# A change to a kernel

A Trainium2 kernel in Tile. Each change is traced through the code before it is run; then its result is given, and at the end why.

## The inputs

From the reference program:

~~~python
kernel_name = 'mk_adj_resnorm_d2_adj_1024_1dfe27'
def setup_inputs(seed: int = 0):
    np.random.seed(seed)
    _w = jnp.asarray
    def _rec_inputs():
        import jax
        import jax.numpy as jnp
        _gk = jax.random.key(seed)
        x = 7.22e-05 + 1 * jax.random.normal(jax.random.fold_in(_gk, 1), (2708, 1024), jnp.float32)
        _a = jax.random.bernoulli(jax.random.fold_in(_gk, 2), 0.00295421, (2708, 2708))
        _a = jnp.logical_or(_a, jnp.swapaxes(_a, -1, -2))
        _a = jnp.logical_or(_a, jnp.eye(2708, dtype=bool))
        adj = _a.astype(jnp.int32)
        return x, adj
    x, adj = _rec_inputs()
    def _L0_gnn_setup():
        import jax, jax.numpy as jnp
        import numpy as np
        N, D, O = (8192, 1024, 1024)
        key = jax.random.key(seed)
        ks = jax.random.split(key, 6)
        s = 1.0 / np.sqrt(D)
        x = jax.random.normal(ks[0], (N, D), dtype=jnp.float32)
        adj = jax.random.randint(ks[1], (N, N), 0, 2, dtype=jnp.int32)
        Wf = jax.random.normal(ks[2], (D, D), dtype=jnp.float32) * s
        Wg = jax.random.normal(ks[3], (D, D), dtype=jnp.float32) * s
        W = jax.random.normal(ks[4], (D, O), dtype=jnp.float32) * s
        bf = jnp.zeros((D,), dtype=jnp.float32)
        bg = jnp.zeros((D,), dtype=jnp.float32)
        bW = jnp.zeros((O,), dtype=jnp.float32)
        return {'x': x, 'adj': adj, 'Wf': Wf, 'bf': bf, 'Wg': Wg, 'bg': bg, 'W': W, 'bW': bW}
    _L0_gnn_all = _L0_gnn_setup()
    _L0_gnn_in = {k: v for k, v in _L0_gnn_all.items() if k in ('Wf', 'bf', 'Wg', 'bg', 'W', 'bW', )}
    del _L0_gnn_all
    def _L1_gnn_setup():
        import jax, jax.numpy as jnp
        import numpy as np
        N = 8192
        F_IN = 1024
        F_OUT = 1024
        ALPHA = 0.2
        NEG_INF = -9000000000000000.0
        key = jax.random.key(seed)
        k0, k1, k2, k3, k4 = jax.random.split(key, 5)
        input = jax.random.normal(k0, (N, F_IN), dtype=jnp.float32)
        W = jax.random.normal(k1, (F_IN, F_OUT), dtype=jnp.float32) * np.sqrt(2.0 / (F_IN + F_OUT)).astype(np.float32)
        a1 = jax.random.normal(k2, (F_OUT, 1), dtype=jnp.float32) * 0.05
        a2 = jax.random.normal(k3, (F_OUT, 1), dtype=jnp.float32) * 0.05
        adj = jax.random.randint(k4, (N, N), 0, 2, dtype=jnp.int32)
        return {'input': input, 'adj': adj, 'W': W, 'a1': a1, 'a2': a2}
    _L1_gnn_all = _L1_gnn_setup()
    _L1_gnn_in = {k: v for k, v in _L1_gnn_all.items() if k in ('W', 'a1', 'a2', )}
    del _L1_gnn_all
    return {
        "x": x,
        "adj": adj,
        "L0_gnn_Wf": _L0_gnn_in["Wf"],
        "L0_gnn_bf": _L0_gnn_in["bf"],
        "L0_gnn_Wg": _L0_gnn_in["Wg"],
        "L0_gnn_bg": _L0_gnn_in["bg"],
        "L0_gnn_W": _L0_gnn_in["W"],
        "L0_gnn_bW": _L0_gnn_in["bW"],
        "L1_gnn_W": _L1_gnn_in["W"],
        "L1_gnn_a1": _L1_gnn_in["a1"],
        "L1_gnn_a2": _L1_gnn_in["a2"],
    }
~~~

## The kernel

This version passes the check below. Parts that the changes do not touch are left out, as marked.

~~~python
from contextlib import ExitStack
import concourse.bass as bass
import concourse.tile as tile
from concourse import mybir
from concourse.masks import make_identity
from concourse._compat import with_exitstack
F32 = mybir.dt.float32
BF16 = mybir.dt.bfloat16
I32 = mybir.dt.int32
AF = mybir.ActivationFunctionType
ALU = mybir.AluOpType
AX = mybir.AxisListType
# ... lines 13 to 21 left out
        last = n - 128 * (nb - 1 - k) - 112 * k
# ... lines 23 to 25 left out
CAP = 40
NONE = 8192
# ... lines 28 to 45 left out
        self.tc, self.engine, self.last = tc, engine, None
# ... lines 47 to 80 left out
def listed_path(ctx, tc, x, adj, Wf, bf, Wg, bg, W, bW, W1, a1, a2, out):
    nc = tc.nc
    P = 128
    N, D = x.shape
    KC = D // P
    H = D // 512
    TW = D + 4
    NB = (N + P - 1) // P
    nsize = [min(P, N - P * b) for b in range(NB)]
    NG = (N + 31) // 32
    nrows = [32] + [P] * (NB - 1)
    valid = [N - 32 * (NG - 1)] + [P] * (NB - 1)
    start = [0] + [valid[0] + P * b for b in range(NB - 1)]
    groups = [[0]] + [list(range(g, g + 4)) for g in range(1, NG, 4)]
    QT = CAP // 4
    Q = 4
    assert len(TILES) == NG == 4 * NB - 3 and max(TILES) <= QT
    R0, R1 = 20, 33
    covers = lambda r: next(g for g in range(1, NG + 1, 4) if sum(TILES[:g]) >= r)
    NSL0 = covers(R1)
    pe, dve, act, pool, sp = (InOrder(tc, e) for e in (nc.tensor, nc.vector, nc.scalar, nc.gpsimd, nc.sync))
    const = ctx.enter_context(tc.tile_pool(name="const", bufs=1))
    small = ctx.enter_context(tc.tile_pool(name="small", bufs=3))
    dram = ctx.enter_context(tc.tile_pool(name="dram", bufs=1, space=bass.MemoryType.DRAM))
    ps_t = ctx.enter_context(tc.tile_pool(name="ps_t", bufs=2, space=bass.MemoryType.PSUM))
    ps_m = ctx.enter_context(tc.tile_pool(name="ps_m", bufs=2, space=bass.MemoryType.PSUM))
    ps_s = ctx.enter_context(tc.tile_pool(name="ps_s", bufs=1, space=bass.MemoryType.PSUM))
    LD = dram.tile([N * Q, QT], I32, name="LD")
# ... lines 109 to 148 stand in the diff
            in_offset=bass.IndirectOffsetOnAxis(ap=idx, axis=0), bounds_check=rows - 1, oob_is_err=False)
    wm = ctx.enter_context(tc.tile_pool(name="wm", bufs=1))
    M = wm.tile([P, KC, D], F32, name="M")
# ... lines 152 to 197 stand in the diff
            at = 0
            for n, a, b in BLOCKS:
                for k, (g0, g1) in ((0, a), (2, b)):
                    if g1 == g0 + 1:
                        nc.gpsimd.iota(h[:, at:at + n, k:k + 2], pattern=[[2, n], [1, 2]], base=g0,
                                       channel_multiplier=0, allow_small_or_imprecise_dtypes=True)
                    else:
# ... lines 205 to 212 stand in the diff
                    nc.gpsimd.tensor_copy(t, rest)
                    nc.gpsimd.dma_start(dst[i:i + 1], t)
                    if i < 2:
# ... lines 216 to 222 stand in the diff
                order += [(Wf, k)] + ([(Wg, k)] if k >= 4 else [])
            order += [(W1, k) for k in range(KC)]
            loaded = []
            def load_weights(upto):
                while len(loaded) < min(upto, len(order)):
                    w, k = order[len(loaded)]
                    t = stage.tile([P, D], F32, name="rows")
                    act.dma_start(t, w[k * P:(k + 1) * P, :])
                    loaded.append(t)
            at = iter(range(len(order)))
            def turned(dst):
                n = next(at)
                load_weights(n + 3)
                t = loaded[n]
                for k0 in range(0, KC, 4):
                    pt = ps_t.tile([P, 4, P], F32, name="pt")
# ... lines 239 to 352 stand in the diff
                    if r + 1 < CAP // 8:
                        nc.vector.match_replace(flat[:n], top, flat[:n], 0.0)
                j2 = cands.tile([P, CAP], F32, name="j2")
                nc.vector.tensor_scalar(j2[:n], L[:n, b, :], 0.0, 0.0, op0=ALU.is_gt, op1=ALU.add,
                                        accum_out=cnt[:n, b:b + 1])
# ... lines 358 to 440 stand in the diff
            pt = ps_t.tile([P, 4, P], F32, name="pt")
            at = slice(64, 64 + n) if halves and k0 and n < P else slice(0, n)
            for k in range(4):
                pe.transpose(pt[:, k, :n], rows[at, (k0 + k) * P:(k0 + k + 1) * P], ident[at, at])
            pts.append(pt)
        yield
        for k0, pt in zip(range(0, KC, 4), pts):
            if halves and k0 and n == P:
                for a, b in ((0, 64), (64, 0)):
                    act.copy(dst[:, k0:k0 + 4, a:a + 64], pt[:, :, b:b + 64])
            else:
                act.copy(dst[:, k0:k0 + 4, :n], pt[:, :, :n])
    def product(n, xT, w, row=None):
        pm = ps_m.tile([P, H, 512], F32, name="pm")
# ... lines 455 to 461 left out
    def half_product(pm, h, n, xT, w, row=None):
# ... lines 463 to 466 left out
    def two_products(n, xT, w, row=None):
        halves = [ps_m.tile([P, H, 512], F32, name="pm") for h in range(H)]
# ... lines 469 to 474 left out
    def split_product(xT, w, parts, row=None, pm=None):
        pm = ps_m.tile([P, H, 512], F32, name="pm") if pm is None else pm
        for h in range(H):
            c = slice(h * 512, (h + 1) * 512)
            if row is not None:
                pe.matmul(pm[:32, h, :], pick[:, row:row + 1].to_broadcast([P, 32]), rows3[:, c], start=True, stop=False)
            for k in range(KC // Q):
                for p in range(Q):
                    i = p * KC // Q + k
                    pe.matmul(pm[32 * p:32 * p + 32, h, :], xT[:, i, :32], w[:, i, c],
                              start=(k == 0 and (row is None or p > 0)), stop=(k + 1 == KC // Q))
        yield
        act.copy(parts, flat(pm))
        yield
        pm = ps_m.tile([P, H, 512], F32, name="pm")
        for h in range(H):
            pe.matmul(pm[:, h, :], rep, parts[:, h * 512:(h + 1) * 512], start=True, stop=True)
        return pm
# ... lines 493 to 498 left out
    flat = lambda pm: pm.rearrange("p h d -> p (h d)")
# ... lines 500 to 516 left out
        for _ in range(3):
# ... lines 518 to 542 left out
    class Layer:
# ... lines 544 to 592 left out
        def sums(self, u, po, y):
            place = lambda k, h: 32 * ((k + 2 * h) % 4)
            def totals():
                pt = ps_t.tile([P, 4, P], F32, name="pt")
# ... lines 597 to 631 left out
            for h in range(H):
                rows = slice(0, P) if u.G == 4 else slice(place(0, h), place(0, h) + 32)
                c = slice(h * 512, (h + 1) * 512)
                act.activation(y[rows, c], po[rows, h, :], AF.Copy, scale=ri[rows, h:h + 1])
    def masked(u, ks=None):
# ... lines 637 to 641 left out
    class Halves(Layer):
        def soft(self, u, ks):
            k0, n = ks[0], len(ks)
            sc, shape = u.sc[:, k0:k0 + n, :], [P, n, u.T]
# ... lines 646 to 676 left out
        def sums(self, u, po, ks):
# ... lines 678 to 696 left out
        def out(self, u, po, ks, y):
            for rows in self.spans(ks):
                act.activation(y[rows], po[rows], AF.Copy, scale=u.ri[ks[0]][rows])
        def turn(self, y, ks, dst):
            pts = []
            for rows in self.spans(ks):
                pts.append(ps_t.tile([P, 4, P], F32, name="pt"))
                for c in range(4):
                    pe.transpose(pts[-1][:, c, rows], y[rows, c * P:(c + 1) * P], ident[rows, rows])
            yield
            n = 32 * len(ks)
            for h in range(H):
                act.copy(dst[:, 4 * h:4 * h + 4, 32 * ks[0]:32 * ks[0] + n], pts[h % len(pts)][:, :, 64 * h:64 * h + n])
    def load_lists(b):
        for g in groups[b]:
            gather(pool, SL[:, g, :], LD[:, :], idq[:, g:g + 1], N * Q)
    def spread(v, n, name):
        qd = small.tile([P, Q], F32, name=name)
# ... lines 715 to 723 stand in the diff
        seq = [1, 0, *range(2, NB)]
        units = cut(R0, 2, seq)
        lay = Layer(units, [ring], D, x, stp)
        xb, q, qd, F, Fr, xTs, yTs, Wp, y, Z = ({} for _ in range(10))
        def load_x(b):
            xb[b] = xp.tile([P, D], F32, name="xb") if b > 0 else zs[:, :D]
            gather(pool, xb[b][:nrows[b]], x, ids[:nrows[b], b:b + 1])
        def dot(a, v, n, col):
            j = jp.tile([P, D], BF16, name="j")
            dve.scalar_tensor_tensor(j[:n], a, 1.0, v[:n], op0=ALU.mult, op1=ALU.mult, accum_out=col)
        def q_dot(b):
            n = nrows[b]
            qs = small.tile([P, 1], F32, name="qs")
            dot(xb[b][:n], rb, n, qs[:n])
# ... lines 738 to 740 left out
            pt = ps_t.tile([P, 4, P], F32, name="pt")
# ... lines 742 to 745 left out
        def x_turn(b):
            xTs[b] = tp.tile([P, KC, P], F32, name="xT")
            for _ in turn(xb[b], nrows[b], xTs[b]):
                pass
        def f_product(b):
            F[b] = product(nrows[b], xTs.pop(b), M, 0)
        def replicate(b, k):
            Fr[b, k] = frp.tile([P, D], F32, name="Fr")
# ... lines 754 to 767 left out
        def close(b):
            n, m, z = nrows[b], valid[b], Z.pop(b)
            pm = Wp.pop(b)
            def add(h):
# ... lines 772 to 775 left out
            steps = norm(z, n, None if b + 1 < NB else add)
# ... lines 777 to 782 left out
            dot(z[:n, :D], u2b, n, z[:n, D:D + 1])
            dot(z[:n, :D], u1b, n, f1[:n, b:b + 1])
            yield
            if z is not zs:
                pool.memset(z[:, D + 1:], 0.0)
            scatter(T1[:, :], ids[:m, b:b + 1], z[:m])
        def first_gathers(g0, g1):
            at = lay.first[g0]
            dve.tensor_scalar(SL0[:, at:at + g1 - g0], SL[:, g0:g1, :], float(N - 1), None, op0=ALU.min)
            lay.gathers()
        load_x(1)
        load_x(0)
        load_lists(1)
        load_lists(0)
        q_dot(1)
        q_dot(0)
# ... lines 799 to 804 stand in the diff
        lay.most = len(units[0].tiles)
        lay.gathers()
# ... lines 807 to 843 stand in the diff
        dots(units[0], 0, len(units[0].tiles))
        lay.most = len(lay.order)
        for g in range(5, max(g for _, g, _ in lay.order[:lay.count]) + 1, 4):
            first_gathers(g, g + 4)
        soft(units[0])
        for _ in spread2:
            pass
        closing, loaded = iter(()), 3
        for k, u in enumerate(units):
# ... lines 853 to 857 left out
            po = ps_s.tile([P, H, 512], F32, name="po")
            y[b] = yp.tile([P, D], F32, name="y")
# ... lines 860 to 890 left out
                    Wp[back] = whole(split_product(yTs.pop(back)[0], Wt, frp.tile([P, D], F32, name="Fr"), 1))
# ... lines 892 to 903 left out
            yT = tp.tile([P, KC, P], F32, name="xT")
            steps = turn(y[b], nrows[b], yT, halves=True)
# ... lines 906 to 923 left out
        for _ in yTs[b][1]:
            pass
        Wp[b] = two_products(P, yTs.pop(b)[0], Wt, 1)
        for _ in closing:
            pass
        for _ in close(b):
            pass
    with ExitStack() as s1s:
        new_pool = lambda name, bufs: s1s.enter_context(tc.tile_pool(name=name, bufs=bufs))
        tp, yp = (new_pool(n, 2) for n in ("tp1", "yp1"))
# ... lines 934 to 951 left out
        pt = ps_t.tile([P, 4, P], F32, name="pt")
# ... lines 953 to 997 left out
            pt = ps_t.tile([P, 4, P], F32, name="pt")
# ... lines 999 to 1005 left out
        banks = ps_s.tile([P, H, 512], F32, name="po")
# ... lines 1007 to 1009 left out
                pm.append(ps_m.tile([P, H, 512], F32, name="pm"))
# ... lines 1011 to 1019 left out
        for n, (u, ks) in enumerate(parts):
# ... lines 1021 to 1055 left out
        for _ in turn_half(*turning):
            pass
        for _ in closing:
# ... lines 1059 to 1062 left out
        for _ in closing:
            pass
        for _ in close1(b, prod):
# ... lines 1066 to 1083 left out
):
    nc = tc.nc
    P = 128
    N, D = x.shape
    KC = D // P
    H = D // 512
    size = split_nodes(N)
    NB = len(size)
# ... lines 1092 to 1099 left out
    NG = len(groups)
    gw = [sum(size[i] for i in g) for g in groups]
    goff = [off[g[0]] for g in groups]
    const = ctx.enter_context(tc.tile_pool(name="const", bufs=1))
    small = ctx.enter_context(tc.tile_pool(name="small", bufs=2))
    dram = ctx.enter_context(tc.tile_pool(name="dram", bufs=1, space=bass.MemoryType.DRAM))
    ps_m = ctx.enter_context(tc.tile_pool(name="ps_m", bufs=2, space=bass.MemoryType.PSUM))
    ps_t = ctx.enter_context(tc.tile_pool(name="ps_t", bufs=2, space=bass.MemoryType.PSUM))
    ps_o = ctx.enter_context(tc.tile_pool(name="ps_o", bufs=2, space=bass.MemoryType.PSUM))
# ... lines 1109 to 1112 left out
    G = const.tile([P, KC * N], F32, name="G")
    gT = G.rearrange("p (k n) -> p k n", k=KC)
    ident = const.tile([P, P], F32, name="ident")
# ... lines 1116 to 1120 left out
    f1 = const.tile([P, NB], F32, name="f1")
    f2 = const.tile([P, NB], F32, name="f2")
    turn = [0]
# ... lines 1124 to 1131 left out
            pt = ps_t.tile([P, 4, P], F32, name="pt")
# ... lines 1133 to 1135 left out
    with tc.tile_pool(name="wring", bufs=8) as wring, tc.tile_pool(name="bwp", bufs=1) as bwp:
# ... lines 1137 to 1154 left out
                pm = ps_m.tile([P, 512], F32, name="pm")
# ... lines 1156 to 1189 left out
                pm = ps_m.tile([P, 512], F32, name="pm")
# ... lines 1191 to 1200 left out
            po = ps_o.tile([P, H, 512], F32, name="po")
# ... lines 1202 to 1219 left out
        t = att.tile([P, 512], I32, name="adj")
# ... lines 1221 to 1230 left out
        po = ps_o.tile([P, H, 512], F32, name="po")
        def turn_group(q):
            pt = ps_t.tile([P, 4, P], F32, name="pt")
# ... lines 1234 to 1256 left out
        rows = slice(off[i], off[i] + n)
# ... lines 1258 to 1284 left out
            pm = ps_m.tile([P, 512], F32, name="pm")
# ... lines 1286 to 1314 left out
        po = attend(i, hooks)
# ... lines 1316 to 1325 left out
        po = ps_o.tile([P, H, 512], F32, name="po")
# ... lines 1327 to 1335 left out
        pt = ps_t.tile([P, 4, P], F32, name="pt")
# ... lines 1337 to 1356 left out
        po = attend(i, hooks)
# ... lines 1358 to 1361 left out
def kernel(**inputs):
# ... lines 1363 to 1369 left out
    for name in _INS:
        a = _np.ascontiguousarray(inputs[name])
        arrays[f"in_{name}_dram"] = a
        args.append(nc.dram_tensor(f"in_{name}_dram", a.shape, _mybir.dt.from_np(a.dtype), kind="ExternalInput").ap())
    for i, (shape, dtype) in enumerate(_OUTS):
        dt = _mybir.dt.from_np(_np.dtype(dtype))
        args.append(nc.dram_tensor(f"out_{i}_dram", shape, dt, kind="ExternalOutput").ap())
# ... lines 1377 to 1381 left out
~~~

## The check

Each version is built for the chip and then run in the instruction-level simulator with its race detector on. The run must end, and the outputs must be finite and agree with the reference within bounds. A version can fail by a data race, a semaphore race, a deadlock, NaN or inf, wrong values, a read of memory that it has not written, or a refusal by the build. The simulator fills memory that was never written with NaN and refuses most reads of bytes that still belong to an earlier tile. Tile gives a tile its slot at its first write; tiles of one tag take their slots in the order in which the code first writes them, while other ready work may be reordered; a deadlock over slots is found when the kernel is built. The race detector takes semaphore waits and drains, with what follows from them, as order. Queue order serves between TensorE's matmuls and transposes, except in the row-tile case below; on another engine it does not order a compute instruction's write after an earlier compute instruction's read, whatever the distance. It also counts as data races, when nothing orders them, two engines on one PSUM bank and 32-partition quadrant, reads included; two matmuls from different row tiles of one tiling mode into one bank and quadrant; and two Pool instructions in which different Q7 cores both read or both write the same 16 partitions, the cores being counted from each operand's start partition. A wait on an engine's compute instruction covers its earlier compute instructions. Most reads of SBUF or PSUM bytes last written under another tensor's name are refused, padding included.

## Change 1, to the kernel above

~~~diff
--- before.py
+++ after.py
@@ -109,40 +109,40 @@
     T1 = dram.tile([N, TW], F32, name="T1")
     X1S = dram.tile([N, D], F32, name="X1S")
     ident = const.tile([P, P], F32, name="ident")
-    make_identity(nc, ident)
     ones = const.tile([P, 1], F32, name="ones")
-    nc.gpsimd.memset(ones, 1.0)
     pick = const.tile([P, 2], BF16, name="pick")
-    nc.gpsimd.memset(pick, 0.0)
-    nc.gpsimd.memset(pick[0:3, 0:1], 1.0)
-    nc.gpsimd.memset(pick[32:35, 1:2], 1.0)
     stack = const.tile([P, 32], F32, name="stack")
     rep = const.tile([P, Q, 32], F32, name="rep")
     quad = const.tile([P, Q], F32, name="quad")
-    nc.gpsimd.memset(quad, 0.0)
-    for q in range(Q):
-        rows = slice(32 * q, 32 * q + 32)
-        nc.gpsimd.tensor_copy(stack[rows], ident[rows, rows])
-        nc.gpsimd.memset(quad[rows, q:q + 1], 1.0)
-    for q in range(Q):
-        nc.gpsimd.tensor_copy(rep[:, q, :], stack)
-    rep = rep.rearrange("p q i -> p (q i)")
     SL = const.tile([P, NG, QT], I32, name="SL")
     SL0 = const.tile([P, NSL0, QT], I32, name="SL0")
     ids = const.tile([P, NB], I32, name="ids")
-    nc.gpsimd.memset(ids[:, 0:1], 0)
     idq = const.tile([P, NG], I32, name="idq")
     flag = const.tile([1, 1], I32, name="flag")
     bad = const.tile([P, 4], F32, name="bad")
     f1 = const.tile([P, NB], F32, name="f1")
-    nc.gpsimd.memset(f1, 0.0)
     s0 = const.tile([P, 1], F32, name="s0")
+    cols = const.tile([P, 4, KC], F32, name="cols")
+    bgc, bfc, ac = cols[:, 0, :], cols[:, 1, :], cols[:, 2:4, :]
     rows3 = const.tile([P, D], BF16, name="rows3")
-    nc.gpsimd.memset(rows3, 0.0)
     c3, b3 = rows3[0:3], rows3[32:35]
     scores = [const.tile([P, Q, QT], F32, name=f"scores{i}") for i in range(2)]
-    for t in scores:
-        nc.gpsimd.memset(t, 0.0)
+    def constants():
+        nc.gpsimd.memset(ones, 1.0)
+        nc.gpsimd.memset(pick, 0.0)
+        nc.gpsimd.memset(pick[0:3, 0:1], 1.0)
+        nc.gpsimd.memset(pick[32:35, 1:2], 1.0)
+        nc.gpsimd.memset(quad, 0.0)
+        for q in range(Q):
+            rows = slice(32 * q, 32 * q + 32)
+            nc.gpsimd.tensor_copy(stack[rows], ident[rows, rows])
+            nc.gpsimd.memset(quad[rows, q:q + 1], 1.0)
+        for q in range(Q):
+            nc.gpsimd.tensor_copy(rep[:, q, :], stack)
+        nc.gpsimd.memset(ids[:, 0:1], 0)
+        nc.gpsimd.memset(f1, 0.0)
+        for t in scores:
+            nc.gpsimd.memset(t, 0.0)
     def gather(engine, dst, table, idx, rows=N):
         engine.indirect_dma_start(
             out=dst, out_offset=None, in_=table,
@@ -152,46 +152,70 @@
     rb = wm.tile([P, D], F32, name="rb")
     u1b = wm.tile([P, D], F32, name="u1b")
     u2b = wm.tile([P, D], F32, name="u2b")
+    s0s = ExitStack()
+    Wt = s0s.enter_context(tc.tile_pool(name="w0", bufs=1, side="right")).tile([P, KC, D], F32, name="Wt")
+    def u_product(h):
+        half = slice(h * 512, (h + 1) * 512)
+        pm = ps_m.tile([P, H, 512], F32, name="pm")
+        for i in range(KC):
+            for j in range(2):
+                pe.matmul(pm[64 * j:64 * j + 64, 0, :], ac[:, j, i:i + 1].to_broadcast([P, 64]),
+                          Wt[:, i, half], start=(i == 0), stop=(i == KC - 1))
+        def take():
+            for j, u in enumerate((u1b, u2b)):
+                mine, other = 64 * j, 64 - 64 * j
+                act.copy(u[mine:mine + 64, half], pm[mine:mine + 64, 0, :])
+                for q in (0, 32):
+                    act.copy(u[other + q:other + q + 32, half], pm[mine + q:mine + q + 32, 0, :])
+        return take
     NSEG, SEG = 20, 136
     NCL = QT + 1
     with tc.tile_pool(name="pre", bufs=1) as pre:
         iota = pre.tile([P, N], F32, name="iota")
         nc.gpsimd.iota(iota, pattern=[[-1, N]], base=NONE, channel_multiplier=0,
                        allow_small_or_imprecise_dtypes=True)
+        PART = 5 * SEG
+        last = N - P * (NB - 1)
+        assert last <= 32 and Q * PART >= N
+        far = pre.tile([P, 1], F32, name="far")
+        for q in range(Q):
+            nc.gpsimd.memset(far[32 * q:32 * q + 32], -float(PART * q))
+        make_identity(nc, ident)
         L = pre.tile([P, NB, CAP], F32, name="L")
         PL = pre.tile([P, NB, Q, QT], I32, name="PL")
         tot = pre.tile([P, NB], F32, name="tot")
+        tot2 = pre.tile([P, 1], F32, name="tot2")
         cnt = pre.tile([P, NB], F32, name="cnt")
         cls = pre.tile([P, NB], F32, name="cls")
         for t in (tot, cnt, cls):
             nc.vector.memset(t, -1.0)
         nc.vector.memset(L[:, NB - 1, :], 0.0)
+        nc.vector.memset(rows3, 0.0)
         none = pre.tile([P, 1], F32, name="none")
         nc.gpsimd.memset(none, float(NONE))
-        def ramp(name, count, step, base, dtype=F32, part=0):
-            t = pre.tile([P, count], dtype, name=name)
-            nc.gpsimd.iota(t, pattern=[[step, count]], base=base, channel_multiplier=part,
-                           allow_small_or_imprecise_dtypes=True)
-            return t
-        fours = ramp("fours", QT, 4, 0)
-        classes = ramp("classes", NCL, 1, 0)
-        lows = ramp("lows", 32, 1, 0)
+        fours = pre.tile([P, QT], F32, name="fours")
+        classes = pre.tile([P, NCL], F32, name="classes")
+        lows = pre.tile([P, 32], F32, name="lows")
         highs = pre.tile([P, NG], F32, name="highs")
-        rows512 = ramp("rows512", NB, 512, 0)
-        part4 = ramp("part4", 1, 0, 0, part=4)
+        rows512 = pre.tile([P, NB], F32, name="rows512")
+        part4 = pre.tile([P, 1], F32, name="part4")
         lower = pre.tile([P, P], BF16, name="lower")
-        nc.gpsimd.memset(lower, 1.0)
-        nc.gpsimd.affine_select(lower, lower, pattern=[[1, P]], compare_op=ALU.is_gt, fill=0.0,
-                                base=0, channel_multiplier=-1)
         early = pre.tile([P, NB, NB], F32, name="early")
-        nc.gpsimd.memset(early, 1.0)
-        nc.gpsimd.affine_select(early, early, pattern=[[1, NB], [-1, NB]], compare_op=ALU.is_gt, fill=0.0,
-                                base=0, channel_multiplier=0)
         onesb = pre.tile([P, P], BF16, name="onesb")
-        nc.gpsimd.memset(onesb, 1.0)
         qcol = pre.tile([P, 1], F32, name="qcol")
-        for q in range(Q):
-            nc.gpsimd.memset(qcol[32 * q:32 * q + 32], float(q))
+        def ramps():
+            for t, step, part in ((fours, 4, 0), (classes, 1, 0), (lows, 1, 0), (rows512, 512, 0), (part4, 0, 4)):
+                nc.gpsimd.iota(t, pattern=[[step, t.shape[1]]], base=0, channel_multiplier=part,
+                               allow_small_or_imprecise_dtypes=True)
+            nc.gpsimd.memset(lower, 1.0)
+            nc.gpsimd.affine_select(lower, lower, pattern=[[1, P]], compare_op=ALU.is_gt, fill=0.0,
+                                    base=0, channel_multiplier=-1)
+            nc.gpsimd.memset(early, 1.0)
+            nc.gpsimd.affine_select(early, early, pattern=[[1, NB], [-1, NB]], compare_op=ALU.is_gt, fill=0.0,
+                                    base=0, channel_multiplier=0)
+            nc.gpsimd.memset(onesb, 1.0)
+            for q in range(Q):
+                nc.gpsimd.memset(qcol[32 * q:32 * q + 32], float(q))
         def fill_highs():
             nc.gpsimd.memset(highs[:, 0:1], float(GROUPS[0]))
             h = highs[:, 1:].rearrange("p (b k) -> p b k", k=4)
@@ -205,8 +229,69 @@
                         for i, g in enumerate((g0, g1)):
                             nc.gpsimd.memset(h[:, at:at + 1, k + i:k + i + 1], float(g))
                 at += n
-        with tc.tile_pool(name="adjp", bufs=3) as adjp, tc.tile_pool(name="cands", bufs=2) as cands, \
-                tc.tile_pool(name="wt", bufs=1) as wt, tc.tile_pool(name="stage", bufs=3) as stage:
+        bc = lambda t, k, shape: t.unsqueeze(k).to_broadcast(shape)
+        def ranks():
+            eq = pre.tile([P, NB, NCL], F32, name="eq")
+            gt = pre.tile([P, NB, NCL], F32, name="gt")
+            nc.vector.tensor_tensor(eq, bc(cls, 2, [P, NB, NCL]), bc(classes, 1, [P, NB, NCL]), op=ALU.is_equal)
+            nc.vector.tensor_tensor(gt, bc(cls, 2, [P, NB, NCL]), bc(classes, 1, [P, NB, NCL]), op=ALU.is_gt)
+            sumb = pre.tile([P, 2, NCL], BF16, name="sumb")
+            with nc.allow_low_precision("sums of up to 22"):
+                nc.vector.tensor_reduce(sumb[:, 0, :], eq.rearrange("p b e -> p e b"), AX.X, ALU.add)
+                nc.vector.tensor_reduce(sumb[:, 1, :], gt.rearrange("p b e -> p e b"), AX.X, ALU.add)
+            pt = ps_t.tile([P, 4, P], F32, name="pt")
+            pe.matmul(pt[:, 0, :NCL], lower, sumb[:, 0, :], start=True, stop=False)
+            pe.matmul(pt[:, 0, :NCL], onesb, sumb[:, 1, :], start=False, stop=True)
+            same = pre.tile([P, NB, NB], F32, name="same")
+            nc.vector.tensor_tensor(same, bc(cls, 2, [P, NB, NB]), bc(cls, 1, [P, NB, NB]), op=ALU.is_equal)
+            nc.vector.tensor_mul(same, same, early)
+            rank = pre.tile([P, 2, NB], F32, name="rank")
+            nc.vector.tensor_reduce(rank[:, 0, :], same, AX.X, ALU.add)
+            nc.vector.tensor_tensor(eq, eq, bc(pt[:, 0, :NCL], 1, [P, NB, NCL]), op=ALU.mult)
+            nc.vector.tensor_reduce(rank[:, 1, :], eq, AX.X, ALU.add)
+            ranki = pre.tile([P, NB], I32, name="ranki")
+            nc.vector.tensor_add(ranki, rank[:, 0, :], rank[:, 1, :])
+            hl = pre.tile([P, 2, NB], I32, name="hl")
+            nc.vector.tensor_scalar(hl[:, 0, :], ranki, 5, None, op0=ALU.logical_shift_right)
+            nc.vector.tensor_scalar(hl[:, 1, :], ranki, 31, None, op0=ALU.bitwise_and)
+            hlf = pre.tile([P, 2, NB], F32, name="hlf")
+            nc.vector.tensor_copy(hlf, hl)
+            low = pre.tile([P, NB, 32], F32, name="low")
+            nc.vector.tensor_tensor(low, bc(hlf[:, 1, :], 2, [P, NB, 32]), bc(lows, 1, [P, NB, 32]), op=ALU.is_equal)
+            low4 = pre.tile([P, NB, 2, 32], BF16, name="low4")
+            act.activation(low4[:, :, 0, :], low, AF.Copy, scale=part4)
+            nc.vector.tensor_tensor(low4[:, :, 1, :], low, bc(rows512, 2, [P, NB, 32]), op=ALU.mult)
+            hot = pre.tile([P, NB, NG], BF16, name="hot")
+            for b0, b1 in ((0, NB // 2), (NB // 2, NB)):
+                shape = [P, b1 - b0, NG]
+                nc.vector.tensor_tensor(hot[:, b0:b1], bc(hlf[:, 0, b0:b1], 2, shape), bc(highs, 1, shape),
+                                        op=ALU.is_equal)
+            yield
+            pt = ps_t.tile([P, 4, P], F32, name="pt")
+            for b in range(NB):
+                n = nsize[b]
+                pe.matmul(pt[:64, 0, :NG], low4[:n, b].rearrange("p j i -> p (j i)"), hot[:n, b, :],
+                                 start=(b == 0), stop=(b == NB - 1))
+            at64 = pre.tile([64, NG], F32, name="at64")
+            nc.vector.tensor_copy(at64, pt[:64, 0, :NG])
+            pt = ps_t.tile([P, 4, P], F32, name="pt")
+            pe.matmul(pt[:, 0, :NG], rep[:64], at64, start=True, stop=True)
+            nc.vector.tensor_scalar(ids[:32, 0:1], pt[:32, 0, 0:1], 0.25, None, op0=ALU.mult)
+            nc.vector.tensor_scalar(idq, pt[:, 0, :NG], qcol, None, op0=ALU.add)
+            for q in range(Q):
+                rows = slice(32 * q, 32 * q + 32)
+                nc.vector.tensor_scalar(ids[rows, 1:], pt[rows, 0, 1:NG].rearrange("p (b g) -> p g b", g=Q)[:, q, :],
+                                        0.25, None, op0=ALU.mult)
+            t = pre.tile([P, NB], F32, name="badt")
+            nc.vector.scalar_tensor_tensor(t, tot, 1.0, cnt, op0=ALU.mult, op1=ALU.not_equal, accum_out=bad[:, 1:2])
+            t = pre.tile([P, NB], F32, name="badu")
+            nc.vector.tensor_scalar(t, cnt, 0.0, 0.0, op0=ALU.is_equal, op1=ALU.add, accum_out=bad[:, 2:3])
+            t = pre.tile([P, NB], F32, name="badv")
+            nc.vector.tensor_scalar(t, L[:, :, 0], float(NONE), 0.0, op0=ALU.is_gt, op1=ALU.add,
+                                    accum_out=bad[:, 3:4])
+            yield
+        with tc.tile_pool(name="cands", bufs=2) as cands, tc.tile_pool(name="stage", bufs=3) as stage, \
+                tc.tile_pool(name="adjp", bufs=3) as adjp, tc.tile_pool(name="wt", bufs=1) as wt:
             def row_parts(rest, dst):
                 for i in range(3):
                     t = pre.tile([1, 512], BF16, name="part", bufs=2)
@@ -216,7 +301,6 @@
                         nxt = pre.tile([1, 512], F32, name="rest", bufs=3)
                         nc.gpsimd.tensor_tensor(nxt, rest, t, op=ALU.subtract)
                         rest = nxt
-            WfT = wt.tile([P, KC, D], F32, name="WfT")
             half_tile = lambda: wt.tile([P, KC, 512], F32, name="halfT", bufs=2)
             order = [(Wg, k) for k in range(4)]
             for k in range(KC):
@@ -239,114 +323,78 @@
                     for i in range(4):
                         pe.transpose(pt[:, i, :], t[:, (k0 + i) * P:(k0 + i + 1) * P], ident)
                     act.copy(dst[:, k0:k0 + 4, :], pt)
+            late, WgT = [], {}
+            def m_product(k, h):
+                pm = ps_m.tile([P, H, 512], F32, name="pm")
+                for i in range(KC):
+                    if i == KC // 2:
+                        yield 2
+                    pe.matmul(pm[:, 0, :], Wt[:, i, k * P:(k + 1) * P], WgT[h][:, i, :],
+                              start=(i == 0), stop=(i == KC - 1))
+                late.append(lambda: act.copy(M[:, k, h * 512:(h + 1) * 512], pm[:, 0, :]))
+                yield 2
+            def c_product(h):
+                half = slice(h * 512, (h + 1) * 512)
+                pm = ps_m.tile([P, H, 512], F32, name="pm")
+                for i in range(KC):
+                    if i == KC // 2:
+                        yield 2
+                    pe.matmul(pm[0:64, 0, :], bfc[:, i:i + 1].to_broadcast([P, 64]), WgT[h][:, i, :],
+                              start=(i == 0), stop=(i == KC - 1))
+                    pe.matmul(pm[64:128, 0, :], bgc[:, i:i + 1].to_broadcast([P, 64]),
+                              Wt[:, i, half], start=(i == 0), stop=(i == KC - 1))
+                def take():
+                    crow = pre.tile([1, 512], F32, name="rest", bufs=3)
+                    act.copy(crow, pm[0:1, 0, :])
+                    act.copy(rb[64:128, half], pm[64:128, 0, :])
+                    for q in range(2):
+                        act.copy(rb[32 * q:32 * q + 32, half], pm[64 + 32 * q:96 + 32 * q, 0, :])
+                    row_parts(crow, c3[:, half])
+                late.append(take)
+                yield 2
             def weights():
-                late = []
-                def flush():
-                    while late:
-                        late.pop(0)()
-                def m_product(k, h):
-                    pm = ps_m.tile([P, H, 512], F32, name="pm")
-                    for i in range(KC):
-                        pe.matmul(pm[:, 0, :], WfT[:, i, k * P:(k + 1) * P], WgT[h][:, i, :],
-                                  start=(i == 0), stop=(i == KC - 1))
-                    late.append(lambda: act.copy(M[:, k, h * 512:(h + 1) * 512], pm[:, 0, :]))
-                def c_product(h):
-                    half = slice(h * 512, (h + 1) * 512)
-                    pm = ps_m.tile([P, H, 512], F32, name="pm")
-                    for i in range(KC):
-                        pe.matmul(pm[0:64, 0, :], bfc[:, i:i + 1].to_broadcast([P, 64]), WgT[h][:, i, :],
-                                  start=(i == 0), stop=(i == KC - 1))
-                        pe.matmul(pm[64:128, 0, :], bgc[:, i:i + 1].to_broadcast([P, 64]),
-                                  WfT[:, i, half], start=(i == 0), stop=(i == KC - 1))
-                    def take():
-                        crow = pre.tile([1, 512], F32, name="rest", bufs=3)
-                        act.copy(crow, pm[0:1, 0, :])
-                        act.copy(rb[64:128, half], pm[64:128, 0, :])
-                        for q in range(2):
-                            act.copy(rb[32 * q:32 * q + 32, half], pm[64 + 32 * q:96 + 32 * q, 0, :])
-                        row_parts(crow, c3[:, half])
-                    late.append(take)
-                def u_product(h, wT):
-                    half = slice(h * 512, (h + 1) * 512)
-                    pm = ps_m.tile([P, H, 512], F32, name="pm")
-                    for i in range(KC):
-                        for j in range(2):
-                            pe.matmul(pm[64 * j:64 * j + 64, 0, :], ac[:, j, i:i + 1].to_broadcast([P, 64]),
-                                      wT[:, i, :], start=(i == 0), stop=(i == KC - 1))
-                    def take():
-                        for j, u in enumerate((u1b, u2b)):
-                            mine, other = 64 * j, 64 - 64 * j
-                            act.copy(u[mine:mine + 64, half], pm[mine:mine + 64, 0, :])
-                            for q in (0, 32):
-                                act.copy(u[other + q:other + q + 32, half], pm[mine + q:mine + q + 32, 0, :])
-                    late.append(take)
                 four = pre.tile([32, P], F32, name="four")
                 for i, v in enumerate((bg, bf, a1, a2)):
                     act.dma_start(four[8 * i:8 * i + 8], v.rearrange("(k p) -> k p" if i < 2 else "(k p) o -> k (p o)", p=P))
-                cols = pre.tile([P, 4, KC], F32, name="cols")
-                bgc, bfc, ac = cols[:, 0, :], cols[:, 1, :], cols[:, 2:4, :]
-                WgT = {0: half_tile()}
+                WgT[0] = half_tile()
                 for k in range(4):
                     turned(WgT[0][:, :, k * P:(k + 1) * P])
+                    yield 1
                 pt = ps_t.tile([P, 4, P], F32, name="pt")
                 pe.transpose(pt[:, 0, :32], four, ident[:32, :32])
                 act.copy(cols.rearrange("p v k -> p (v k)"), pt[:, 0, :32])
-                yield
                 WgT[1] = half_tile()
                 for k in range(KC):
-                    flush()
-                    turned(WfT[:, :, k * P:(k + 1) * P])
+                    turned(Wt[:, :, k * P:(k + 1) * P])
+                    yield 1
                     if k >= 4:
                         turned(WgT[1][:, :, (k - 4) * P:(k - 3) * P])
-                    m_product(k, 0)
-                    if k in (2, 5):
-                        half = slice(k // 3 * 512, k // 3 * 512 + 512)
-                        brow = pre.tile([1, 512], F32, name="rest", bufs=3)
-                        act.dma_start(brow, bW[half].rearrange("(o d) -> o d", o=1))
-                        row_parts(brow, b3[:, half])
-                    yield
-                flush()
-                c_product(0)
+                        yield 1
+                    yield from m_product(k, 0)
+                for h in range(H):
+                    yield from c_product(h)
                 t = pre.tile([P, KC], F32, name="bfbg")
                 t1 = pre.tile([P, 1], F32, name="bfbg1")
                 nc.vector.scalar_tensor_tensor(t, bfc, 1.0, bgc, op0=ALU.mult, op1=ALU.mult, accum_out=t1)
                 pt = ps_t.tile([P, 4, P], F32, name="pt")
                 pe.matmul(pt[:, 0, 0:1], ones.to_broadcast([P, P]), t1, start=True, stop=True)
                 act.copy(s0, pt[:, 0, 0:1])
-                yield
-                W1T = None
                 for k in range(KC):
-                    flush()
-                    if k >= 4:
-                        W1T = W1T or half_tile()
-                        turned(W1T[:, :, (k - 4) * P:(k - 3) * P])
-                    m_product(k, 1)
-                    yield
-                flush()
-                c_product(1)
-                yield
-                flush()
-                u_product(0, W1T)
-                W1T = half_tile()
-                for k in range(4):
-                    turned(W1T[:, :, k * P:(k + 1) * P])
-                yield
-                flush()
-                u_product(1, W1T)
-                yield
-                flush()
-            def lists(b):
-                n = nsize[b]
-                t = adjp.tile([P, N], I32, name="adj")
-                sp.dma_start(t[:n], adj[b * P:b * P + n, :])
-                k = t.bitcast(F32)
-                act.activation(k[:n], t[:n], AF.Relu, accum_out=tot[:n, b:b + 1])
-                for cut in ([slice(0, 10 * SEG), slice(10 * SEG, N)] if b == 0 else [slice(0, N)]):
-                    nc.gpsimd.tensor_tensor(k[:n, cut], k[:n, cut], iota[:n, cut], op=ALU.mult)
-                cand = cands.tile([P, NSEG, 8], F32, name="cand")
-                for s in range(NSEG):
-                    nc.vector.max(cand[:n, s, :], k[:n, s * SEG:min((s + 1) * SEG, N)])
-                flat = cand.rearrange("p s e -> p (s e)")
+                    yield from m_product(k, 1)
+                    if k == 3:
+                        act.dma_start(u1b[0:1], bW.rearrange("(o d) -> o d", o=1))
+                for k in range(KC):
+                    turned(Wt[:, :, k * P:(k + 1) * P])
+                    yield 1
+            steps, spent = weights(), [0]
+            def work(upto):
+                while spent[0] < upto:
+                    old = list(late)
+                    late.clear()
+                    spent[0] += next(steps, upto)
+                    for take in old:
+                        take()
+            def best(b, n, flat):
                 for r in range(CAP // 8):
                     top = L[:n, b, r * 8:(r + 1) * 8]
                     nc.vector.max(top, flat[:n])
@@ -358,83 +406,78 @@
                 j3 = cands.tile([P, QT], F32, name="j3")
                 nc.vector.tensor_scalar(j3[:n], fours[:n], cnt[:n, b:b + 1], 0.0, op0=ALU.is_lt, op1=ALU.add,
                                         accum_out=cls[:n, b:b + 1])
+            def lists(b):
+                t = adjp.tile([P, N], I32, name="adj")
+                k = t.bitcast(F32)
+                cuts = [slice(0, 10 * SEG), slice(10 * SEG, N)] if b == 0 else [slice(0, N)]
+                for c in cuts:
+                    sp.dma_start(t[:, c], adj[b * P:(b + 1) * P, c])
+                for c, total in zip(cuts, (tot[:, b:b + 1], tot2)):
+                    act.activation(k[:, c], t[:, c], AF.Relu, accum_out=total)
+                for c in cuts:
+                    nc.gpsimd.tensor_tensor(k[:, c], k[:, c], iota[:, c], op=ALU.mult)
+                cand = cands.tile([P, NSEG, 8], F32, name="cand")
+                for s in range(NSEG):
+                    nc.vector.max(cand[:, s, :], k[:, s * SEG:min((s + 1) * SEG, N)])
+                best(b, P, cand.rearrange("p s e -> p (s e)"))
+            def short_lists():
+                t = u2b[:, :PART].bitcast(I32)
+                k, iota4 = u2b[:, :PART], u1b[:, :PART]
+                for q in range(Q):
+                    w = min(PART, N - PART * q)
+                    act.dma_start(t[32 * q:32 * q + last, :w], adj[N - last:N, q * PART:q * PART + w])
+                act.activation(iota4, iota[:, :PART], AF.Identity, bias=far)
+                cand4 = u2b[:, PART + 4 + Q * 40:PART + 4 + Q * 40 + 41]
+                act.activation(k, t, AF.Relu, accum_out=cand4[:, 40:41])
+                nc.gpsimd.tensor_tensor(k, k, iota4, op=ALU.mult)
+                for s in range(5):
+                    nc.vector.max(cand4[:, s * 8:s * 8 + 8], k[:, s * SEG:(s + 1) * SEG])
+                return cand4
+            def short_best(cand4):
+                tots, cand = u2b[:, PART:PART + Q], u2b[:, PART + 4:PART + 4 + Q * 40]
+                for q in range(Q):
+                    rows = slice(32 * q, 32 * q + last)
+                    sp.dma_start(cand[:last, 40 * q:40 * q + 40], cand4[rows, :40])
+                    sp.dma_start(tots[:last, q:q + 1], cand4[rows, 40:41])
+                return cand, tots
+            def short_end(cand, tots):
+                nc.vector.tensor_reduce(tot[:last, NB - 1:NB], tots[:last], AX.X, ALU.add)
+                best(NB - 1, last, cand)
             def keep_lists(b):
                 n = nsize[b]
                 act.activation(PL[:n, b], L[:n, b].rearrange("p (t q) -> p q t", q=Q), AF.Relu,
                                      scale=-1.0, bias=none[:n])
                 act.dma_start(LD.rearrange("(n q) t -> n (q t)", q=Q)[b * P:b * P + n, :],
                                     PL[:n, b].rearrange("p q t -> p (q t)"))
-            steps = weights()
-            for b in range(NB):
+            nc.vector.memset(u2b[:, :PART], 0.0)
+            cand4 = short_lists()
+            load_weights(1)
+            for b in range(NB - 1):
                 lists(b)
-                if b > 2:
-                    keep_lists(b - 3)
+                if b == 0:
+                    constants()
+                if b == 1:
+                    ramps()
+                if b == 2:
+                    tail = short_best(cand4)
+                if b == 3:
+                    short_end(*tail)
+                    nc.vector.tensor_add(tot[:, 0:1], tot[:, 0:1], tot2)
                 if b == 4:
                     fill_highs()
-                if b > 0:
-                    next(steps, None)
-            for b in range(NB - 3, NB):
+                if b > 3:
+                    keep_lists(b - 4)
+                work(4 * b + 6)
+            for b in (*range(NB - 5, NB - 2), NB - 1, NB - 2):
                 keep_lists(b)
-            for _ in steps:
-                pass
-        bc = lambda t, k, shape: t.unsqueeze(k).to_broadcast(shape)
-        eq = pre.tile([P, NB, NCL], F32, name="eq")
-        gt = pre.tile([P, NB, NCL], F32, name="gt")
-        nc.vector.tensor_tensor(eq, bc(cls, 2, [P, NB, NCL]), bc(classes, 1, [P, NB, NCL]), op=ALU.is_equal)
-        nc.vector.tensor_tensor(gt, bc(cls, 2, [P, NB, NCL]), bc(classes, 1, [P, NB, NCL]), op=ALU.is_gt)
-        sumb = pre.tile([P, 2, NCL], BF16, name="sumb")
-        with nc.allow_low_precision("sums of up to 22"):
-            nc.vector.tensor_reduce(sumb[:, 0, :], eq.rearrange("p b e -> p e b"), AX.X, ALU.add)
-            nc.vector.tensor_reduce(sumb[:, 1, :], gt.rearrange("p b e -> p e b"), AX.X, ALU.add)
-        pt = ps_t.tile([P, 4, P], F32, name="pt")
-        pe.matmul(pt[:, 0, :NCL], lower, sumb[:, 0, :], start=True, stop=False)
-        pe.matmul(pt[:, 0, :NCL], onesb, sumb[:, 1, :], start=False, stop=True)
-        same = pre.tile([P, NB, NB], F32, name="same")
-        nc.vector.tensor_tensor(same, bc(cls, 2, [P, NB, NB]), bc(cls, 1, [P, NB, NB]), op=ALU.is_equal)
-        nc.vector.tensor_mul(same, same, early)
-        rank = pre.tile([P, 2, NB], F32, name="rank")
-        nc.vector.tensor_reduce(rank[:, 0, :], same, AX.X, ALU.add)
-        nc.vector.tensor_tensor(eq, eq, bc(pt[:, 0, :NCL], 1, [P, NB, NCL]), op=ALU.mult)
-        nc.vector.tensor_reduce(rank[:, 1, :], eq, AX.X, ALU.add)
-        ranki = pre.tile([P, NB], I32, name="ranki")
-        nc.vector.tensor_add(ranki, rank[:, 0, :], rank[:, 1, :])
-        hl = pre.tile([P, 2, NB], I32, name="hl")
-        nc.vector.tensor_scalar(hl[:, 0, :], ranki, 5, None, op0=ALU.logical_shift_right)
-        nc.vector.tensor_scalar(hl[:, 1, :], ranki, 31, None, op0=ALU.bitwise_and)
-        hlf = pre.tile([P, 2, NB], F32, name="hlf")
-        nc.vector.tensor_copy(hlf, hl)
-        low = pre.tile([P, NB, 32], F32, name="low")
-        nc.vector.tensor_tensor(low, bc(hlf[:, 1, :], 2, [P, NB, 32]), bc(lows, 1, [P, NB, 32]), op=ALU.is_equal)
-        low4 = pre.tile([P, NB, 2, 32], BF16, name="low4")
-        act.activation(low4[:, :, 0, :], low, AF.Copy, scale=part4)
-        nc.vector.tensor_tensor(low4[:, :, 1, :], low, bc(rows512, 2, [P, NB, 32]), op=ALU.mult)
-        hot = pre.tile([P, NB, NG], BF16, name="hot")
-        for b0, b1 in ((0, NB // 2), (NB // 2, NB)):
-            shape = [P, b1 - b0, NG]
-            nc.vector.tensor_tensor(hot[:, b0:b1], bc(hlf[:, 0, b0:b1], 2, shape), bc(highs, 1, shape),
-                                    op=ALU.is_equal)
-        pt = ps_t.tile([P, 4, P], F32, name="pt")
-        for b in range(NB):
-            n = nsize[b]
-            pe.matmul(pt[:64, 0, :NG], low4[:n, b].rearrange("p j i -> p (j i)"), hot[:n, b, :],
-                             start=(b == 0), stop=(b == NB - 1))
-        at64 = pre.tile([64, NG], F32, name="at64")
-        nc.vector.tensor_copy(at64, pt[:64, 0, :NG])
-        pt = ps_t.tile([P, 4, P], F32, name="pt")
-        pe.matmul(pt[:, 0, :NG], rep[:64], at64, start=True, stop=True)
-        nc.vector.tensor_scalar(ids[:32, 0:1], pt[:32, 0, 0:1], 0.25, None, op0=ALU.mult)
-        nc.vector.tensor_scalar(idq, pt[:, 0, :NG], qcol, None, op0=ALU.add)
-        for q in range(Q):
-            rows = slice(32 * q, 32 * q + 32)
-            nc.vector.tensor_scalar(ids[rows, 1:], pt[rows, 0, 1:NG].rearrange("p (b g) -> p g b", g=Q)[:, q, :],
-                                    0.25, None, op0=ALU.mult)
-        t = pre.tile([P, NB], F32, name="badt")
-        nc.vector.scalar_tensor_tensor(t, tot, 1.0, cnt, op0=ALU.mult, op1=ALU.not_equal, accum_out=bad[:, 1:2])
-        t = pre.tile([P, NB], F32, name="badu")
-        nc.vector.tensor_scalar(t, cnt, 0.0, 0.0, op0=ALU.is_equal, op1=ALU.add, accum_out=bad[:, 2:3])
-        t = pre.tile([P, NB], F32, name="badv")
-        nc.vector.tensor_scalar(t, L[:, :, 0], float(NONE), 0.0, op0=ALU.is_gt, op1=ALU.add,
-                                accum_out=bad[:, 3:4])
+            work(89)
+            ranking = ranks()
+            next(ranking)
+            work(94)
+            next(ranking)
+            work(97)
+            for h in range(H):
+                row_parts(u1b[0:1, h * 512:(h + 1) * 512], b3[:, h * 512:(h + 1) * 512])
     def turn(rows, n, dst, halves=False):
         pts = []
         for k0 in range(0, KC, 4):
@@ -715,9 +758,8 @@
         dve.tensor_scalar(qd[:n], quad[:n], v, None, op0=ALU.mult)
         return qd
     ring = ctx.enter_context(tc.tile_pool(name="ring", bufs=1)).tile([P, R0, TW], F32, name="ring")
-    with ExitStack() as s0s:
+    with s0s:
         new_pool = lambda name, bufs: s0s.enter_context(tc.tile_pool(name=name, bufs=bufs))
-        Wt = new_pool("w0", 1).tile([P, KC, D], F32, name="Wt")
         tp, frp = new_pool("tp", 2), new_pool("frp", Q)
         stp, xp, yp, jp = (new_pool(n, 1) for n in ("stp0", "xp", "yp", "jp0"))
         zs = new_pool("zp", 1).tile([P, TW], F32, name="z")
@@ -799,6 +841,7 @@
         lay.most = len(units[0].tiles) // 2
         first_gathers(1, 5)
         x_turn(1)
+        takes = [u_product(0)]
         spread0, spread1 = q_spread(0), q_spread(1)
         next(spread1)
         load_x(2)
@@ -807,37 +850,47 @@
         load_lists(2)
         lay.most += len(units[1].tiles)
         first_gathers(0, 1)
-        x_turn(0)
         halves = two_products(P, xTs.pop(1), M, 0)
+        takes.pop()()
         pool.memset(zs[:, D:], 0.0)
         load_lists(3)
         next(spread0)
         for steps in (spread1, spread0):
             for _ in steps:
                 pass
+        xTs[0] = tp.tile([P, KC, P], F32, name="xT")
+        turn0 = turn(xb[0], nrows[0], xTs[0])
+        next(turn0)
+        for k in range(Q):
+            Fr[1, k] = frp.tile([P, D], F32, name="Fr")
+        def take_half(copy, ks, h):
+            c = slice(h * 512, (h + 1) * 512)
+            for k in ks:
+                for p in range(Q):
+                    copy(Fr[1, k][32 * p:32 * p + 32, c], halves[h][32 * k:32 * k + 32, h, :])
+        take_half(act.copy, (0, 1), 0)
+        take_half(dve.tensor_copy, (2, 3), 0)
+        take_half(act.copy, (0, 1), 1)
+        for _ in turn0:
+            pass
+        small_f = split_product(xTs.pop(0), M, yp.tile([P, D], F32, name="y"), 0,
+                                ps_s.tile([P, H, 512], F32, name="po"))
+        next(small_f)
         xTs[2] = tp.tile([P, KC, P], F32, name="xT")
         turn2 = turn(xb[2], nrows[2], xTs[2])
         next(turn2)
-        small_f = split_product(xTs.pop(0), M, yp.tile([P, D], F32, name="y"), 0,
-                                ps_s.tile([P, H, 512], F32, name="po"))
+        take_half(act.copy, (2, 3), 1)
+        for _ in turn2:
+            pass
         next(small_f)
-        for k in range(Q):
-            Fr[1, k] = frp.tile([P, D], F32, name="Fr")
-        for ks in ((0, 1), (2, 3)):
-            for h in range(H):
-                c = slice(h * 512, (h + 1) * 512)
-                for k in ks:
-                    for p in range(Q):
-                        act.copy(Fr[1, k][32 * p:32 * p + 32, c], halves[h][32 * k:32 * k + 32, h, :])
-            for _ in turn2:
-                pass
-        next(small_f)
+        takes = [u_product(1)]
         q_dot(2)
         load_x(3)
         load_lists(4)
         f_product(2)
         spread2 = q_spread(2)
         next(spread2)
+        takes.pop()()
         Fr[0, 0] = zs[:, :D]
         act.copy(Fr[0, 0], flat(whole(small_f)))
         act.dma_start(Wt, W.rearrange("(k p) d -> p k d", p=P))
~~~

### Trace

1. The hunks, in order.
   - Constants: most Pool memsets and copies move into `constants()`. `cols` moves to `const`, the memset of `rows3` goes to VectorE, and `rep = rep.rearrange(...)` disappears.
   - `pre` setup: `Wt` opens early on the right side in `s0s`. `u_product` is redefined on `Wt`. `far` and `tot2` are new. `fours`, `classes`, `lows`, `rows512`, `part4`, `lower`, `early`, `onesb` and `qcol` are declared only, and written in `ramps()`.
   - Ranking moves into the generator `ranks()`, and the inner pools are reordered.
   - Weights: `WfT` becomes `Wt`, products become generators that yield costs, and `late` is drained by `work`.
   - Lists: `lists` is split, with `best`, `short_lists`, `short_best` and `short_end`. The last block borrows `u1b` and `u2b`. The main loop has a new schedule.
   - Layer 0: `with s0s:`, `u_product(0)` and `u_product(1)` between gathers, and `take_half` copies on ScalarE and VectorE.

2. Constants. `make_identity(nc, ident)` still stands before the loop, so the transposes in `turned` and the copies into `stack` find `ident` written. `ones` is first read by the `s0` product, after spent cost 56, while `constants()` runs at b = 0. `quad`, `pick`, `f1` and `scores` are not read in or before the loop in the printed lines. These close on `if b == 0: constants()`.

3. Does `rep` keep a legal shape? It is now `[P, 4, 32]`, and the printed readers are `pe.matmul(pt[:, 0, :NG], rep[:64], at64, ...)` and `pe.matmul(pm[:, h, :], rep, parts[...])`. The free bytes are contiguous, 4 × 32 = 128 columns, so the data is the same. Whether the builder takes a stationary operand with two free dims is not shown by any printed line, and the Trainium skill does not say. This stays open as a possible refusal and is met only in `ranks()`.

4. Space. `WfT` (32768 B) leaves `wt` and `Wt` (32768 B) is added beside it.
   - `wm` 45056 + `Wt` 32768 + `wt` 32768 + `stage` 12288 + `adjp` 3 × 10848 = 32544 + `cands` about 1728 come to 157152 B.
   - `pre`, padded to 32 B, comes to about 44960 B: `iota` 10848, `L` and `PL` 7040, `rest` and `part` 8192, `hot` 3744, `low` and `low4` 5632, and smaller tiles.
   - `const` is near 8200 B. The sum is about 210300 B of about 212800, plus `small`, whose total cannot be formed.
   - Against the earlier version the same tiles are counted, plus two padded columns, `far` and `tot2`, 64 B. The move shows no new overflow if pools reserve their totals.

5. The short block. `last` = 2708 − 128·21 = 20 and `PART` = 680. For q = 0, `w` = 680; for q = 3, `w` = 2708 − 2040 = 668. `nc.vector.memset(u2b[:, :PART], 0.0)` precedes, so rows 20 to 31 of each quadrant and columns 668 to 679 of q = 3 read zero. `far` makes `iota4` equal to 8192 − 680q − c, the right value. The scratch `cand4` spans columns 844 to 884, `cand` 684 to 843, `tots` 680 to 683, all inside 1024 and disjoint. `short_end` reads only `[:last]`, which the SBUF copies filled. This closes.

6. Totals. At b = 0 the second cut sums into `tot2`, and `nc.vector.tensor_add(tot[:, 0:1], tot[:, 0:1], tot2)` at b = 3 joins it before `badt`. Rows of the last block beyond 20 keep −1 in both `tot` and `cnt`, and so agree.

7. Work counts. Four turns cost 4. Eight rounds of turn plus product cost 8·5 + 4 = 44, giving 48. Two `c_product` calls give 56, eight second-half products 88, and eight turns 96. `work(89)` stops after the first W1 turn, and `work(97)` meets the generator's end through `next(steps, upto)`. Each pending take runs after the next half step, so at most two `pm` tiles are open, which matches `bufs=2`. The third `pm` waits for a copy already written on ScalarE whose own input is complete. No slot cycle appears.

8. Who writes the ramps before their first reads? `classes`, `lows`, `rows512`, `part4`, `lower`, `early`, `onesb` and `qcol` are read in `ranks()`, called after the whole loop, so `ramps()` at b = 1 precedes them. `highs` is filled at b = 4. Those close. `fours` has a different reader, followed next.

9. `fours` is read by `best`: `nc.vector.tensor_scalar(j3[:n], fours[:n], cnt[:n, b:b + 1], 0.0, op0=ALU.is_lt, ...)`. The last line of `lists(b)` is `best(b, P, cand.rearrange("p s e -> p (s e)"))`. The loop by hand:
   - b = 0: `lists(0)` reads `fours`; then `constants()`, which does not write it; then `work(6)`, whose steps do not either.
   - b = 1: `lists(1)` reads `fours` again; only then `if b == 1: ramps()`.
   - b = 2 and later: `fours` holds 0, 4, ..., 36.

   Does anything earlier fill it? The old `fours = ramp("fours", QT, 4, 0)` wrote at the declaration; the new line is the bare `fours = pre.tile([P, QT], F32, name="fours")`. The only iota into it is the first tuple of `ramps()`. The calls before the loop are the memset of `u2b`, `short_lists()` and `load_weights(1)`; none names `fours`.

10. Could reordering rescue it? The read stands ahead of the write in traced order, so the dependency is a write after a read: the iota must stay behind the two reads. There is not even a slot for the tile before its first write. On every schedule blocks 0 and 1 compare against 10 columns of unwritten memory. If the run continued, `is_lt` on NaN would spoil `cls` for 256 nodes, but the illegal read comes first.

11. Remaining places. `bW` lands in `u1b[0:1]` at k = 3 of the second products, after the Pool product on `iota4` in traced order, and is consumed by `row_parts` before `u_product` overwrites `u1b`; Tile sees both under the one name. `u_product(1)` reads `Wt` before `act.dma_start(Wt, W...)`. `keep_lists` covers 0 to 16 in the loop, then 17, 18, 19, 21, 20. `take_half` reads `halves[0]` and `halves[1]`, separate PSUM tiles. ScalarE and VectorE do read different quadrants of one bank for h = 0 (ks 0, 1 against 2, 3), and the Trainium skill states that different quadrants of a bank run clean together. No earlier fault shows.

12. Weighing. The read of `fours` at b = 0 is certain on every schedule and is met at the very first list. The forecast is a read of never-written memory: the ramp was deferred to b = 1 while its first reader runs at b = 0.

Verdict before the run: it reads memory that it has not written, or goes out of bounds (chance of passing: 4 in 100).

### Result

The version read memory that it had not written, or went out of bounds.

~~~text
RuntimeError: Attempt to read data for sbuf tensor fours_131 (id: 38) accessed memory that's uninitialized
~~~

## Trying a fix

Steps 9 and 10 found it: `fours_131` (id: 38) is the tile that `best` reads in blocks 0 and 1, before `ramps()` writes it. The repair fills `fours` at its declaration. Step 3's open doubt goes too: `rep` is declared flat again.

~~~diff
--- before.py
+++ after.py
@@ -113,5 +113,5 @@
     pick = const.tile([P, 2], BF16, name="pick")
     stack = const.tile([P, 32], F32, name="stack")
-    rep = const.tile([P, Q, 32], F32, name="rep")
+    rep = const.tile([P, Q * 32], F32, name="rep")
     quad = const.tile([P, Q], F32, name="quad")
     SL = const.tile([P, NG, QT], I32, name="SL")
@@ -139,5 +139,5 @@
             nc.gpsimd.memset(quad[rows, q:q + 1], 1.0)
         for q in range(Q):
-            nc.gpsimd.tensor_copy(rep[:, q, :], stack)
+            nc.gpsimd.tensor_copy(rep[:, 32 * q:32 * q + 32], stack)
         nc.gpsimd.memset(ids[:, 0:1], 0)
         nc.gpsimd.memset(f1, 0.0)
@@ -195,4 +195,6 @@
         nc.gpsimd.memset(none, float(NONE))
         fours = pre.tile([P, QT], F32, name="fours")
+        nc.gpsimd.iota(fours, pattern=[[4, QT]], base=0, channel_multiplier=0,
+                       allow_small_or_imprecise_dtypes=True)
         classes = pre.tile([P, NCL], F32, name="classes")
         lows = pre.tile([P, 32], F32, name="lows")
@@ -205,5 +207,5 @@
         qcol = pre.tile([P, 1], F32, name="qcol")
         def ramps():
-            for t, step, part in ((fours, 4, 0), (classes, 1, 0), (lows, 1, 0), (rows512, 512, 0), (part4, 0, 4)):
+            for t, step, part in ((classes, 1, 0), (lows, 1, 0), (rows512, 512, 0), (part4, 0, 4)):
                 nc.gpsimd.iota(t, pattern=[[step, t.shape[1]]], base=0, channel_multiplier=part,
                                allow_small_or_imprecise_dtypes=True)
~~~

The iota into `fours` is traced before every `best`, so each read waits for it; the other ramps are read only in `ranks()`, after the loop. `rep` keeps its 128 columns and gives its matmuls the earlier two-dimensional shape. No tile grows. What remains is risk the early stop hid: the total of `small`, and the three `pm` tiles around `u_product(0)` and `two_products`, whose take is traced last but needs no later matmul. A pass is likely. Chance of passing: 82 in 100.

The patched version passed the check.

The pass confirms that `fours` now precedes every `best`; the patched version was not run on a chip. It cures the fault and gives up one deferred iota. The `rep` hunk, tested only with the rest, was not needed for the build, which had accepted the three-dimensional operand; no run shown simulates the matmuls with that operand. "What remains is risk the early stop hid" is false for the total of `small` and a `pm` slot deadlock, which that build had already passed.

## Why change 1 failed

The deciding rule, that a version can fail by a read of memory that it has not written, comes from the check. Before the change, `fours = ramp("fours", QT, 4, 0)` protected these lines by writing the tile where it was declared.

A chip would be harmed too: `cls` for up to 256 nodes would come from leftover SBUF bytes and feed the ranking. Its exact result is not run.

The trace in hindsight. Step 9 decided it by running b = 0 and b = 1 by hand; step 10 rightly ruled out reordering. One clause is false: step 3 says the open `rep` question is met only in `ranks()`, yet `split_product`, which that step itself quotes, passes `rep` as a stationary operand too. The forecast did not rest on it. The failing version got as far as the simulator, so the build took the three-dimensional `rep`; the patched version makes it flat and gives no further evidence on it. The space sum in step 4 used a `const` size that depends on `TILES`, which is left out; the finished build settles that too. The patched version also keeps the `u1b` and `u2b` scratch and the `take_half` copies, which the check accepted.

To carry over. When constant setup is deferred into a function called inside a loop, list each deferred tile's readers, including those inside helpers such as `best`, and compare the first reading trip with the trip that makes the call, and within one trip the order of the two.
